# A change to a kernel

A Trainium2 kernel in Tile. Each change is traced through the code before it is run; then its result is given, and at the end why.

## The inputs

The reference program's inputs, by name, type and shape:

~~~text
L0_attn_x: float32 [8, 512, 128]
L0_attn_time_maa_x: float32 [1, 1, 128]
L0_attn_time_maa: float32 [4, 1, 1, 128]
L0_attn_time_maa_w1: float32 [128, 128]
L0_attn_time_maa_w2: float32 [4, 128, 32]
L0_attn_time_decay: float32 [1, 1, 128]
L0_attn_time_decay_w1: float32 [64, 128]
L0_attn_time_decay_w2: float32 [128, 64]
L0_attn_time_aaaaa: float32 [1, 1, 128]
L0_attn_time_aaa_w1: float32 [16, 128]
L0_attn_time_aaa_w2: float32 [128, 16]
L0_attn_time_kkk_w1: float32 [16, 128]
L0_attn_time_kkk_w2: float32 [128, 16]
L0_attn_gate_w1: float32 [128, 128]
L0_attn_gate_w2: float32 [128, 128]
L0_attn_time_misc_a: float32 [1, 1, 128]
L0_attn_ma_w1: float32 [16, 128]
L0_attn_ma_w2: float32 [128, 16]
L0_attn_time_misc_k: float32 [1, 1, 128]
L0_attn_mk_w1: float32 [16, 128]
L0_attn_mk_w2: float32 [128, 16]
L0_attn_receptance: float32 [128, 128]
L0_attn_key_w: float32 [128, 128]
L0_attn_value: float32 [128, 128]
L0_attn_output: float32 [128, 128]
L0_attn_ln_w: float32 [128]
L0_attn_ln_b: float32 [128]
L0_attn_time_faaaa: float32 [128]
L0_ffn_Wr: float32 [48, 128]
L0_ffn_W1: float32 [48, 4, 128, 128]
L0_ffn_b1: float32 [48, 4, 128]
L0_ffn_W2: float32 [48, 4, 128, 32]
L0_ffn_b2: float32 [48, 4, 32]
L1_attn_Wq: float32 [256, 128]
L1_attn_Wk: float32 [256, 128]
L1_attn_Wv: float32 [128, 128]
L1_attn_Wo: float32 [128, 128]
L1_ffn_Wg: float32 [128, 8]
L1_ffn_W1: float32 [8, 128, 512]
L1_ffn_b1: float32 [8, 512]
L1_ffn_W2: float32 [8, 512, 128]
L1_ffn_b2: float32 [8, 128]
L2_attn_qkv_w: float32 [128, 384]
L2_attn_qkv_b: float32 [384]
L2_attn_out_w: float32 [128, 128]
L2_attn_out_b: float32 [128]
L2_attn_g_attn: float32 [128]
L2_attn_b_attn: float32 [128]
L2_attn_g1: float32 [128]
L2_attn_b1: float32 [128]
L2_attn_g2: float32 [128]
L2_attn_b2: float32 [128]
L2_attn_w_ctx: float32 [128, 128]
L2_attn_w_x: float32 [128, 128]
L2_attn_b_inl: float32 [128]
L2_attn_ff_w1: float32 [128, 512]
L2_attn_ff_b1: float32 [512]
L2_attn_ff_w2: float32 [512, 128]
L2_attn_ff_b2: float32 [128]
L2_ffn_w1_w: float32 [512, 128]
L2_ffn_w1_s: float32 [512]
L2_ffn_w2_w: float32 [512, 128]
L2_ffn_w2_s: float32 [512]
L2_ffn_h1_w: float32 [512, 512]
L2_ffn_h1_s: float32 [512]
L2_ffn_h2_w: float32 [512, 512]
L2_ffn_h2_s: float32 [512]
L2_ffn_w3_w: float32 [128, 512]
L2_ffn_w3_s: float32 [128]
L3_attn_W_in: float32 [128, 812]
L3_attn_W_out: float32 [256, 128]
L3_attn_dt_bias: float32 [4]
L3_attn_B_bias: float32 [4, 128]
L3_attn_C_bias: float32 [4, 128]
L3_attn_B_norm_w: float32 [128]
L3_attn_C_norm_w: float32 [128]
L3_attn_D: float32 [4]
L3_ffn_Wq: float32 [128, 128]
L3_ffn_Wk: float32 [128, 128]
L3_ffn_Wv: float32 [128, 128]
L3_ffn_Wo: float32 [128, 128]
L3_ffn_Wff: float32 [128, 128]
~~~

## The kernel

This version passes the check below. Parts that the changes do not touch are left out, as marked.

~~~python
# ... lines 1 to 4 stand in the diff
from concourse import mybir
from concourse.masks import make_identity
F32 = mybir.dt.float32
BF16 = mybir.dt.bfloat16
I32 = mybir.dt.int32
U32 = mybir.dt.uint32
AF = mybir.ActivationFunctionType
ALU = mybir.AluOpType
AX = mybir.AxisListType
PSUM = bass.MemoryType.PSUM
DRAM = bass.MemoryType.DRAM
P = 128
B = 8
T = 512
C = 128
N = B * T
NT = N // P
JT = T // P
H = 16
LAG = 2
E0, CAP0 = 48, 128
E1, CAP1 = 8, 1024
FF1 = 512
NEG = -1.0e30
class Pack:
    def __init__(self):
        self.parts, self.at, self.n = [], {}, 0
    def add(self, name, a, row=0):
        assert a.ndim == 2 and row + a.shape[0] <= P
        self.parts.append((a, row, self.n))
        self.at[name] = (row, a.shape[0], self.n, a.shape[1])
        self.n += a.shape[1]
    def array(self):
        out = np.zeros((P, self.n), np.float32)
        for a, row, col in self.parts:
            out[row : row + a.shape[0], col : col + a.shape[1]] = a
        return out
class Consts:
    def __init__(self, tile_, at):
        self.t, self.at = tile_, at
    def __getitem__(self, name):
        row, rows, col, cols = self.at[name]
        return self.t[row : row + rows, col : col + cols]
def rows(v):
    return np.tile(np.asarray(v).reshape(1, -1), (P, 1))
def col(v):
    return np.asarray(v).reshape(-1, 1)
def bc(ap, axis, n):
    a = ap.unsqueeze(axis)
    shape = list(a.shape)
    shape[axis] = n
    return a.to_broadcast(shape)
class Kern:
    def __init__(self, ctx, tc):
        self.ctx, self.tc, self.nc = ctx, tc, tc.nc
        nc = self.nc
        self.pers = ctx.enter_context(tc.tile_pool(name="pers", bufs=1))
        self.ps = None
        self.dram = ctx.enter_context(tc.tile_pool(name="dram", bufs=1, space=DRAM))
        self.ident = self.pers.tile([P, P], F32, name="ident")
        make_identity(nc, self.ident)
        self.ones = self.pers.tile([P, P], F32, name="ones")
        nc.gpsimd.memset(self.ones, 1.0)
        self.n_evac = 0
    @contextmanager
    def banks(self, name, **bufs):
        with self.tc.tile_pool(name=name, bufs=1, space=PSUM) as pool:
            old, self.ps = self.ps, (pool, bufs)
            yield
            self.ps = old
    def psum(self, tag, shape):
        pool, bufs = self.ps
        return pool.tile(list(shape), F32, tag=tag, name=tag, bufs=bufs[tag])
    def pa(self, shape=(P, 512)):
        return self.psum("pa", shape)
    def pf(self, shape=(P, 512)):
        return self.psum("pf", shape)
    def pu(self, n):
        return self.psum("pu", (P, n, 512))
    def evac(self, out, in_):
        self.n_evac += 1
        if self.n_evac % 2:
            self.nc.scalar.copy(out, in_)
        else:
            self.nc.vector.tensor_copy(out, in_)
    def load_consts(self, pool, ap, at, name):
        t = pool.tile([P, ap.shape[1]], F32, name=name)
        self.nc.sync.dma_start(t, ap)
        return Consts(t, at)
# ... lines 94 to 97 left out
    def layernorm(self, pool, x, xn, eps, nt=NT, group=8):
        nc = self.nc
        s1 = pool.tile([P, nt], F32, name="ln_s1")
        ss = pool.tile([P, nt], F32, name="ln_ss")
        for g in range(0, nt, group):
# ... lines 103 to 106 left out
            sq = pool.tile([P, group, C], F32, name="ln_sq")
# ... lines 108 to 110 left out
        nc.scalar.activation(std, ss, AF.Sqrt, bias=eps, scale=1.0 / C)
# ... lines 112 to 115 left out
    def to_features(self, src, dst, nt=NT, scale=None, bias=None):
        nc = self.nc
        for g in range(0, nt, 4):
            ps = self.psum("pa" if "pa" in self.ps[1] else "pf", (P, 4, P))
            for i in range(4):
                nc.tensor.transpose(ps[:, i, :], src[:, g + i, :], self.ident)
            out = dst[:, g * P : (g + 4) * P]
            flat = ps.rearrange("p a b -> p (a b)")
            if scale is not None:
                nc.vector.tensor_scalar(out, flat, scale, bias, ALU.mult, ALU.add)
            else:
                self.evac(out, flat)
    def combine(self, pool, x, s, f_dram=None, f=None, x_dram=None):
        nc = self.nc
        G = 8
# ... lines 131 to 145 left out
    def causal(self, a, n=None, src=None):
        pattern = [[1, P]] if n is None else [[0, n], [1, P]]
        self.nc.gpsimd.affine_select(
            a, a if src is None else src, pattern, ALU.is_ge, 0.0, base=0, channel_multiplier=-1
        )
    def score(self, kT, qT, g, i0, n_heads, c0, m, q0, pu, stop=True):
        for i in range(n_heads):
            r = slice((i0 + i) * 32, (i0 + i) * 32 + 32)
            self.nc.tensor.matmul(
                pu[:, i, 0:m], kT[r, g, c0 : c0 + P], qT[r, g, q0 : q0 + m], start=True, stop=stop
            )
    def weigh(self, po, va, at_, i0, n_heads, q0, first, last):
        m = T - q0
        for i in range(n_heads):
            o = slice((i0 + i) * 32, (i0 + i) * 32 + 32)
            self.nc.tensor.matmul(
                po[o, q0:], va[:, i, :], at_[:, i, 0:m], start=first, stop=last
            )
    def normalize(self, pool, out, po, count=None, more=None):
        nc = self.nc
        oT = pool.tile([P, T], F32, name="oT_n")
        self.evac(oT, po)
        ps = self.pf((P, JT, P))
        for qt in range(JT):
# ... lines 170 to 172 left out
        den = pool.tile([P, JT, 4], F32, name="den")
# ... lines 174 to 183 left out
    def padded_values(self, pool, name, ones):
        bufs = [pool.tile([P, JT, H, 32], F32, name=f"{name}{i}") for i in range(2)]
        for t in bufs:
            self.nc.gpsimd.memset(t, 0.0)
            if ones:
                self.nc.gpsimd.memset(t[:, :, :, 8:9], 1.0)
        return bufs
    def project(self, pool, src, w, out, bias=None):
        nc = self.nc
        sT = pool.tile([P, JT * P], F32, name="proj_t")
        self.to_features(src, sT, nt=JT)
        ps = self.pf((P, JT, C))
        for i in range(JT):
            if bias is not None:
                nc.tensor.matmul(ps[:, i, :], self.ones[0:1, :], bias, start=True, stop=False)
            nc.tensor.matmul(ps[:, i, :], sT[:, i * P : (i + 1) * P], w, start=bias is None, stop=True)
        self.evac(out, ps)
        return sT
    def zero_dram(self, pool, d):
        z = pool.tile([P, 8, C], F32, name="zeros")
# ... lines 204 to 220 left out
    one = np.zeros((P, 1), np.float32)
    one[96] = 1.0
    p.add("wa_one", one)
    w2 = np.zeros((P, 3 * C), np.float32)
# ... lines 225 to 227 left out
    w2[96] = np.concatenate([g("time_decay").ravel(), g("time_aaaaa").ravel(), g("time_misc_a").ravel()])
# ... lines 229 to 233 left out
    one = np.zeros((64, 1), np.float32)
    one[48] = 1.0
    p.add("k_one", one)
    w2 = np.zeros((64, 2 * C), np.float32)
# ... lines 238 to 255 left out
def layer0(k, x, A, at):
# ... lines 257 to 260 left out
    with ExitStack() as ctx:
        ctx.enter_context(k.banks("l0p", pa=5, pf=3))
        pool = lambda name, bufs=1, **kw: ctx.enter_context(tc.tile_pool(name=name, bufs=bufs, **kw))
        cp = pool("l0c")
        cn = k.load_consts(cp, A["c0"], at, "c0")
        xT = cp.tile([P, B, T + 1], F32, name="xT0")
# ... lines 267 to 275 left out
        fp = pool("l0f", 1)
# ... lines 277 to 279 left out
        own = cp.tile([P, 4, C], F32, name="own0")
        for i, n in enumerate(("receptance", "key_w", "key_w", "value")):
            nc.gpsimd.tensor_copy(own[:, i, :], cn[n])
        def front(jt):
            G = fp.tile([P, B, C], F32, name="Gt", bufs=2)
            F = {n: fp.tile([P, B, C], F32, name=n) for n in ("Rt", "EWt", "Kt", "Vt", "KNt", "Bt")}
# ... lines 286 to 369 left out
        with tc.tile_pool(name="l0a", bufs=2) as tp, tc.tile_pool(name="l0a1", bufs=1) as tp1:
# ... lines 371 to 427 left out
        ep = pool("l0e", 2)
        bp = pool("l0b", 1)
        up = pool("l0u", 2)
# ... lines 431 to 493 left out
        for jt in range(JT):
            G, KE, S = ready
# ... lines 496 to 546 left out
                oT = bp.tile([P, 4, P], F32, name="oT")
# ... lines 548 to 555 left out
    with tc.tile_pool(name="l0z", bufs=2) as zp:
        k.combine(zp, x, x, f_dram=f_d, x_dram=x_tok)
def heads32(w, n):
    out = np.zeros((w.shape[0], 4, 4, 32), np.float32)
    out[:, :, :, :n] = w.reshape(w.shape[0], 4, 4, n)
    return out.reshape(w.shape[0], 4 * P)
# ... lines 562 to 578 left out
def choose1(k, cn, xT, idx, gate):
    nc, tc = k.nc, k.tc
    M = E1 * NT
    with tc.tile_pool(name="ch", bufs=1) as pool, tc.tile_pool(name="ch2", bufs=2) as pool2:
        tl = lambda name, shape, dt=F32: pool.tile([P, *shape], dt, name=name)
        ps = k.pf((P, NT, E1))
# ... lines 585 to 622 left out
        ps = k.pf()
# ... lines 624 to 654 left out
        ps = k.pf((P, E1, 2, 8))
# ... lines 656 to 665 left out
def layer1(k, x, A, at):
# ... lines 667 to 669 left out
    with ExitStack() as ctx:
        ctx.enter_context(k.banks("l1p", pu=3, pf=2))
        pool = lambda name, bufs=1, **kw: ctx.enter_context(tc.tile_pool(name=name, bufs=bufs, **kw))
        cp = pool("l1c")
        cn = k.load_consts(cp, A["c1"], at, "c1")
        xT = cp.tile([P, N], F32, name="xT1")
        s = cp.tile([P, NT, C], F32, name="s1")
        idx = cp.tile([P, E1, 8], I32, name="idx1")
        gate = cp.tile([P, E1, 8], F32, name="gate1")
        va2 = k.padded_values(cp, "va1", True)
        with tc.tile_pool(name="l1a", bufs=2) as tp, tc.tile_pool(name="l1a1", bufs=1) as tp1:
# ... lines 681 to 690 left out
        wp, ep, qp, sp, yp = (
            work.enter_context(tc.tile_pool(name="l1" + n, bufs=bufs))
            for n, bufs in (("w", 2), ("e", 2), ("q", 2), ("s", LAG + 2), ("y", 2))
        )
        def experts():
            for e in range(E1):
# ... lines 697 to 727 left out
                po = k.pu(2)
# ... lines 729 to 746 left out
        qk, vals = {}, {}
        def project_qk(b, g):
            if g == 0:
                qk[b] = qp.tile([P, 4, T], F32, name="qT"), qp.tile([P, 4, T], F32, name="kT")
            ps = k.pu(2)
            for i, w in enumerate(("Wq", "Wk")):
                nc.tensor.matmul(
                    ps[:, i, :], cn[w][:, g * P : (g + 1) * P], xT[:, b * T : (b + 1) * T], start=True, stop=True
                )
            nc.scalar.copy(qk[b][0][:, g, :], ps[:, 0, :])
            nc.vector.tensor_copy(qk[b][1][:, g, :], ps[:, 1, :])
        def values(b):
            va = va2[b % 2]
# ... lines 760 to 762 left out
            for j in range(JT):
                t0 = (b * JT + j) * P
                nc.tensor.matmul(pv[:, j, :], xT[:, t0 : t0 + P], cn["Wv"], start=True, stop=True)
# ... lines 766 to 768 left out
            for qt in range(JT):
                for kc in range(qt + 1):
                    nc.tensor.matmul(
                        ph[:, qt, :], k.half_causal if kc == qt else k.half, V[:, kc, :],
                        start=(kc == 0), stop=(kc == qt),
                    )
            nc.vector.tensor_copy(hb, ph)
            yb = yp.tile([P, JT, C], F32, name="yb1")
            vals[b] = va, hb, yb
        units = [(b, g, kc) for b in range(B) for g in range(4) for kc in range(JT)]
        held, po = {}, {}
        def sums(u):
            b, g, kc = units[u]
            va, hb, yb = vals[b]
            if kc == 0:
                po[0] = k.pf()
            k.weigh(po[0], va[:, kc, g * 4 : g * 4 + 4], held.pop(u), 0, 4, kc * P, kc == 0, kc == JT - 1)
            if kc < JT - 1:
                return
            gs = slice(g * 32, g * 32 + 32)
            k.normalize(yp, yb[:, :, gs], po[0], k.half_count, hb[:, :, gs])
            if g == 3:
                k.project(yp, yb, cn["Wo"], s[:, b * JT : (b + 1) * JT, :])
        side = experts()
        values(0)
        for g in range(4):
            project_qk(0, g)
        for u, (b, g, kc) in enumerate(units):
            qT, kT = qk[b]
            m = T - kc * P
            at_ = held[u] = sp.tile([P, 4, T], F32, name="at1")
            pairs = [(i, k.pu(2)) for i in (0, 2)]
            for i, pu in pairs:
                k.score(kT, qT, g, i, 2, kc * P, m, kc * P, pu)
            for i, pu in pairs:
                nc.scalar.activation(
                    at_[:, i : i + 2, 0:m], pu[:, :, 0:m], AF.Square, bias=k.rsqrt2, scale=32.0**-0.5
                )
            k.causal(at_[:, :, 0:P], 4)
            if u >= LAG:
                sums(u - LAG)
            if u % 2:
                next(side, None)
            if b + 1 < B and kc == 2:
                project_qk(b + 1, g)
            if b + 1 < B and (g, kc) == (3, 0):
                values(b + 1)
        for u in range(len(units) - LAG, len(units)):
            sums(u)
        for _ in side:
            pass
        work.close()
        zp = pool("l1z", 2)
# ... lines 822 to 849 stand in the diff
    q = Pack()
    for n in ("w1", "w2"):
        q.add(n, f(n + "_w").T)
    for n in ("h1", "h2", "w3"):
        m = f(n + "_w").T
        q.add(n, m.reshape(4, P, m.shape[1]).transpose(1, 0, 2).reshape(P, -1))
    for n in ("w1_s", "w2_s", "h1_s", "h2_s"):
# ... lines 857 to 1085 stand in the diff
ROUND = 1.5 * 2.0**23
NPAR = 44
def pack3(i):
    g = lambda n: np.asarray(i["L3_attn_" + n])
    w = g("W_in")
    p = Pack()
    p.add("zx", w[:, 0:512])
    p.add("bcp", w[:, 512:812])
    p.add("trap", w[:, 776:780])
    p.add("WbT", w[:, 512:640].T)
    p.add("WcT", w[:, 640:768].T)
    p.add("W_out", g("W_out").reshape(2, P, C).transpose(1, 0, 2).reshape(P, 2 * C))
    p.add("dt_bias", rows(g("dt_bias")))
    p.add("D", rows(g("D")))
    p.add("nw", rows(np.concatenate([g("B_norm_w"), g("C_norm_w")])))
    p.add("nwT", np.stack([g("B_norm_w"), g("C_norm_w")], 1))
    p.add("kq", rows(np.concatenate([g("B_bias").ravel(), g("C_bias").ravel()])))
    p.add("kqT", np.concatenate([g("B_bias").reshape(HM, C), g("C_bias").reshape(HM, C)]).T)
    f = lambda n: np.asarray(i["L3_ffn_" + n])
    q = Pack()
    for n in ("Wq", "Wk", "Wv", "Wff"):
        q.add(n, f(n))
    mask = np.zeros((P, 4), np.float32)
    wo = np.zeros((4, 4, 32, C), np.float32)
    for v in range(4):
        for s in range(4):
            mask[s * 32 + v * 8 : s * 32 + v * 8 + 8, v] = 1.0
            wo[v, s, 0:8] = f("Wo")[(4 * s + v) * 8 : (4 * s + v) * 8 + 8]
    q.add("own", mask)
    q.add("Wo", wo.reshape(4, P, C).transpose(1, 0, 2).reshape(P, 4 * C))
    return (p.at, q.at), {"c3": p.array(), "f3": q.array()}
def softplus(nc, pool, x):
    shape = list(x.shape)
    tl = lambda name: pool.tile(shape, F32, name=name)
    e, z, q, p = tl("sp_e"), tl("sp_z"), tl("sp_q"), tl("sp_p")
    nc.scalar.activation(e, x, AF.Abs)
    nc.scalar.activation(e, e, AF.Exp, scale=-1.0)
    nc.vector.tensor_scalar(z, e, 2.0, None, ALU.add)
    nc.vector.reciprocal(z, z)
# ... lines 1125 to 1132 left out
class Layer3:
    def __init__(self, k, ctx, x, A, at, out):
# ... lines 1135 to 1137 left out
        cp = self.pool("c")
        self.cn = k.load_consts(cp, A["c3"], at[0], "c3")
        self.fn = k.load_consts(cp, A["f3"], at[1], "f3")
        cn = self.cn
# ... lines 1142 to 1145 left out
        ps = k.pa()
# ... lines 1147 to 1154 left out
        self.own = cp.tile([P, 4], F32, name="own3")
        nc.vector.tensor_scalar(self.own, self.fn["own"], float(C) ** -0.5, None, ALU.mult)
        self.va2 = [cp.tile([P, JT, C + 24], F32, name=f"va3{i}") for i in range(2)]
        for t in self.va2:
            nc.gpsimd.memset(t, 0.0)
        self.sp2 = self.pool("p", 2)
        self.tp = self.pool("t", 2)
        self.ap = self.pool("a", 1)
        self.mp = self.pool("m", 2)
        self.ep = self.pool("e", LAG + 2)
        self.q = {}
    def layernorm(self, x, xn):
        k, nc = self.k, self.k.nc
        s1 = self.sp2.tile([P, JT], F32, name="s1")
        nc.vector.tensor_reduce(s1, x, AX.X, ALU.add)
        nc.vector.tensor_scalar(s1, s1, 1.0 / C, None, ALU.mult)
        nc.vector.tensor_tensor(xn, x, bc(s1, 2, C), ALU.subtract)
        r = self.rms(xn, JT, 1e-5)
        nc.vector.tensor_tensor(xn, xn, bc(r, 2, C), ALU.mult)
    def rms(self, x, n, eps, floor=False):
        nc = self.k.nc
        sq = self.tp.tile([P, n, C], F32, name="sq", bufs=1)
        nc.scalar.activation(sq, x, AF.Square)
        ss = self.sp2.tile([P, n], F32, name="ss")
        nc.vector.tensor_reduce(ss, sq, AX.X, ALU.add)
        if floor:
            nc.vector.tensor_scalar(ss, ss, eps * eps, None, ALU.max)
        else:
            nc.vector.tensor_scalar(ss, ss, 1.0 / C, eps, ALU.mult, ALU.add)
        r = self.sp2.tile([P, n], F32, name="rs")
        nc.gpsimd.tensor_tensor(r, ss, self.k.minus_half.to_broadcast([P, n]), ALU.pow)
        return r
    def begin(self, b):
        k, nc, cn, fn, tp = self.k, self.k.nc, self.cn, self.fn, self.tp
        bt = slice(b * JT, (b + 1) * JT)
        xn = tp.tile([P, JT, C], F32, name="xn3", bufs=1)
        self.layernorm(self.x[:, bt, :], xn)
        yield
        xT = tp.tile([P, T + 1], F32, name="xT3")
        nc.gpsimd.memset(xT[:, T:], 0.0)
        k.to_features(xn, xT, nt=JT)
        yield
        q = self.q[b] = {"xT": xT}
        q["qT"] = tp.tile([P, 4, T], F32, name="qT3")
        q["kT"] = tp.tile([P, T], F32, name="kT3")
        q["V"] = tp.tile([P, JT, C], F32, name="V3")
        ps = k.pa()
        nc.tensor.matmul(ps, fn["Wk"], xT[:, 0:T], start=True, stop=True)
        nc.scalar.copy(q["kT"], ps)
        ps = k.pa()
        nc.tensor.matmul(ps, fn["Wq"], xT[:, 0:T], start=True, stop=True)
        for v in range(4):
            if v % 2:
                nc.vector.tensor_scalar(q["qT"][:, v, :], ps, self.own[:, v : v + 1], None, ALU.mult)
# ... lines 1209 to 1211 left out
        ps = k.pa((P, JT, C))
        for jt in range(JT):
            nc.tensor.matmul(ps[:, jt, :], xT[:, jt * P : (jt + 1) * P], fn["Wv"], start=True, stop=True)
        k.evac(q["V"], ps)
        q["oT"] = tp.tile([P, 4, T], F32, name="oT3", bufs=1)
# ... lines 1217 to 1220 left out
        k, nc, cn, tp, ap = self.k, self.k.nc, self.cn, self.tp, self.ap
        xT = q["xT"]
# ... lines 1223 to 1242 left out
        sp = sm("sp3", 2, JT, HM)
# ... lines 1244 to 1249 left out
        src = ad.rearrange("p j h n -> p j (h n)")
# ... lines 1251 to 1257 left out
        ps = k.pa((P, 3, JT * HM))
# ... lines 1259 to 1284 left out
        W = JT * HM * NA
        ps = k.pa((P, JT, HM * NA))
        nc.tensor.matmul(ps, k.upto, src, start=True, stop=False)
# ... lines 1288 to 1302 left out
        of = lambda a: a.rearrange("p j h n -> p (j h n)")
        nc.scalar.activation(of(sin), t, AF.Sin)
        nc.scalar.activation(n, t, AF.Sin, scale=0.5)
# ... lines 1306 to 1310 left out
        k, nc, cn, mp, q = self.k, self.k.nc, self.cn, self.mp, self.q[b]
        v, xT = q["v"], q["xT"]
        tl = lambda name, *shape: mp.tile([P, *shape], F32, name=name)
        ps = k.pa()
# ... lines 1315 to 1321 left out
        bias = cn["kq"].rearrange("p (a h n) -> p a h n", a=2, h=HM)
# ... lines 1323 to 1331 left out
        ps = k.pa((P, HM, P))
# ... lines 1333 to 1355 left out
        ps = k.pa((P, HM, P))
# ... lines 1357 to 1372 left out
        py = k.pa((P, 2, HM, HP))
# ... lines 1374 to 1385 left out
        ps = k.pa((P, 2, P))
# ... lines 1387 to 1392 left out
        g, kc = divmod(u, JT)
        va = self.va2[b % 2]
        E, sm = q["held"].pop(u)
        heads = lambda a: a.rearrange("p (i v d) -> p i v d", v=4, d=8)[:, :, g, :]
# ... lines 1397 to 1400 left out
        po = q["po"][g]
# ... lines 1402 to 1410 left out
        g, kc = divmod(u, JT)
# ... lines 1412 to 1418 left out
        for n, pu in enumerate(pus):
            r = slice((i0 + n) * 32, (i0 + n) * 32 + 32)
            nc.tensor.matmul(pu, q["kT"][r, kc * P : (kc + 1) * P], q["qT"][r, g, :], start=True, stop=True)
        for n, pu in enumerate(pus):
# ... lines 1423 to 1426 left out
        k, nc, cn, fn, tp, q = self.k, self.k.nc, self.cn, self.fn, self.tp, self.q.pop(b)
        s = tp.tile([P, JT, C], F32, name="s3", bufs=1)
        ps = k.pa((P, JT, C))
# ... lines 1430 to 1438 left out
        ps = k.pa((P, JT, C))
        for qt in range(JT):
# ... lines 1441 to 1452 left out
        k.to_features(z, zT, nt=JT)
        yield
        f = tp.tile([P, JT, C], F32, name="f3", bufs=1)
        ps = k.pa((P, JT, C))
# ... lines 1457 to 1462 left out
        th = tp.tile([P, JT, C], F32, name="th3", bufs=1)
        nc.scalar.activation(th, f, AF.Tanh, scale=0.5)
        nc.vector.scalar_tensor_tensor(th, th, 1.0, f, ALU.add, ALU.mult)
        nc.vector.scalar_tensor_tensor(th, th, 0.25, s, ALU.mult, ALU.mult)
        bt = slice(b * JT, (b + 1) * JT)
# ... lines 1468 to 1470 left out
def layer3(k, x, A, at):
    with ExitStack() as ctx:
        ctx.enter_context(k.banks("l3p", pu=5, pf=1, pa=2))
        L = Layer3(k, ctx, x, A, at, k.out)
        ctx.enter_context(k.tc.manual_schedule(engines={mybir.EngineType.PE}))
        for _ in L.begin(0):
            pass
        U = 4 * JT
        HEAD = 4
# ... lines 1480 to 1513 left out
    k.eps5 = k.eps_tile(1e-5, "eps5")
    k.eps_gn = k.eps_tile(0.00064, "eps_gn")
    k.rsqrt2 = k.eps_tile(0.5**0.5, "rsqrt2")
    k.minus_half = k.eps_tile(-0.5, "minus_half")
# ... lines 1518 to 1580 left out
~~~

## The check

Each version is built for the chip and then run in the instruction-level simulator with its race detector on. The run must end, and the outputs must be finite and agree with the reference within bounds. A version can fail by a data race, a semaphore race, a deadlock, NaN or inf, wrong values, a read of memory that it has not written, or a refusal by the build. The simulator fills memory that was never written with NaN and refuses most reads of bytes that still belong to an earlier tile. Tile gives a tile its slot at its first write; tiles of one tag take their slots in the order in which the code first writes them, while other ready work may be reordered; a deadlock over slots is found when the kernel is built.

## Change 1, to the kernel above

~~~diff
--- before.py
+++ after.py
@@ -1,4 +1,5 @@
 from contextlib import ExitStack, contextmanager
+from itertools import chain
 import numpy as np
 import concourse.bass as bass
 import concourse.tile as tile
@@ -822,28 +823,35 @@
         k.combine(zp, x, s, f_dram=f_d)
 FF2 = 512
 ITERS = 8
-def bias32(v, n, fill=0.0):
-    out = np.zeros((4, 32, 4), np.float32)
-    out[:, :n, :] = v.reshape(4, 4, n).transpose(1, 2, 0)
-    out[:, n, :] = fill
-    return out.reshape(P, 4)
+def strips2(w):
+    out = np.zeros((w.shape[0], 2, 4, 32), np.float32)
+    out[:, :, :, :16] = w.reshape(w.shape[0], 2, 4, 16)
+    return out.reshape(w.shape[0], 2 * P)
 def pack2(i):
     g = lambda n: np.asarray(i["L2_attn_" + n])
     w, b = g("qkv_w"), g("qkv_b")
     p = Pack()
-    p.add("Wq", heads32(w[:, 0:C], 8))
-    p.add("Wk", heads32(w[:, C : 2 * C], 8))
+    p.add("Wq", strips2(w[:, 0:C]))
+    p.add("Wk", strips2(w[:, C : 2 * C]))
     p.add("Wv", w[:, 2 * C :])
-    p.add("bq", bias32(b[0:C], 8))
-    p.add("bk", bias32(b[C : 2 * C], 8, -1.0))
+    one = np.zeros((4, 32, 2), np.float32)
+    for v in range(2):
+        one[:, v * 8 : v * 8 + 8, v] = 1.0
+    one = one.reshape(P, 2)
+    p.add("own", one)
+    bq, bk = (strips2(b[None, n * C : (n + 1) * C]).reshape(2, P).T for n in range(2))
+    p.add("bq", np.stack([np.where(one[:, v] > 0, bq[:, t], 0.0) for t in range(2) for v in range(2)], 1))
+    bk = bk.copy()
+    bk[16::32] = -1.0
+    p.add("bk", bk)
     p.add("bv", rows(b[2 * C :]))
     for n in ("out_w", "w_ctx", "w_x", "ff_w1"):
         p.add(n, g(n))
-    p.add("out_b", g("out_b").reshape(1, C))
+    p.add("out_b", rows(g("out_b")))
     p.add("out_bc", col(g("out_b")))
     p.add("ff_w2", g("ff_w2").reshape(4, P, C).transpose(1, 0, 2).reshape(P, 4 * C))
     p.add("ff_b1", g("ff_b1").reshape(4, P).T)
-    p.add("ff_b2", g("ff_b2").reshape(1, C))
+    p.add("ff_b2", rows(g("ff_b2")))
     for n in ("g_attn", "b_attn", "g1", "b1", "g2", "b2", "b_inl"):
         p.add(n, col(g(n)))
     f = lambda n: np.asarray(i["L2_ffn_" + n])
@@ -857,229 +865,314 @@
         q.add(n, f(n).reshape(4, P).T)
     q.add("w3_s", rows(f("w3_s")))
     return (p.at, q.at), {"c2": p.array(), "f2": q.array()}
-def ffn2(k, A, at, xn, f):
-    nc, tc = k.nc, k.tc
-    with ExitStack() as ctx:
-        fp = ctx.enter_context(tc.tile_pool(name="l2f", bufs=1))
-        cn = k.load_consts(fp, A["f2"], at, "f2")
-        tp = ctx.enter_context(tc.tile_pool(name="l2t", bufs=2))
-        def hidden(src, w, scale, dst):
+class BySequence:
+    def layernorm(self, x, xn):
+        nc = self.k.nc
+        s1 = self.sp2.tile([P, JT], F32, name="s1")
+        nc.vector.tensor_reduce(s1, x, AX.X, ALU.add)
+        nc.vector.tensor_scalar(s1, s1, 1.0 / C, None, ALU.mult)
+        nc.vector.tensor_tensor(xn, x, bc(s1, 2, C), ALU.subtract)
+        r, v = self.rms(xn, JT, 1e-5)
+        nc.vector.tensor_tensor(xn, xn, bc(r, 2, C), ALU.mult)
+        return r, v
+    def power(self, v):
+        r = self.sp2.tile(list(v.shape), F32, name="rs")
+        self.k.nc.gpsimd.tensor_tensor(r, v, self.k.minus_half.to_broadcast(list(v.shape)), ALU.pow)
+        return r
+    def rms(self, x, n, eps, floor=False):
+        nc = self.k.nc
+        sq = self.tp.tile([P, n, C], F32, name="sq", bufs=1)
+        nc.scalar.activation(sq, x, AF.Square)
+        ss = self.sp2.tile([P, n], F32, name="ss")
+        nc.vector.tensor_reduce(ss, sq, AX.X, ALU.add)
+        if floor:
+            nc.vector.tensor_scalar(ss, ss, eps * eps, None, ALU.max)
+        else:
+            nc.vector.tensor_scalar(ss, ss, 1.0 / C, eps, ALU.mult, ALU.add)
+        return self.power(ss), ss
+class Layer2(BySequence):
+    def __init__(self, k, ctx, x, A, at):
+        self.k, self.x = k, x
+        nc, tc = k.nc, k.tc
+        pool = lambda name, bufs=1: ctx.enter_context(tc.tile_pool(name="l2" + name, bufs=bufs))
+        cp = pool("c")
+        self.cn = cn = k.load_consts(cp, A["c2"], at[0], "c2")
+        self.fn = fn = k.load_consts(cp, A["f2"], at[1], "f2")
+        self.half_s = cp.tile([P, 4], F32, name="half_s")
+        nc.vector.tensor_scalar(self.half_s, fn["w1_s"], 0.5, None, ALU.mult)
+        self.both_s = cp.tile([P, 4], F32, name="both_s")
+        nc.vector.tensor_tensor(self.both_s, self.half_s, fn["w2_s"], ALU.mult)
+        self.out_bc = cp.tile([P, 1], F32, name="out_bc")
+        nc.vector.tensor_scalar(self.out_bc, cn["out_bc"], 100.0, None, ALU.mult)
+        self.g1 = cp.tile([P, 2], F32, name="g1_2")
+        nc.vector.tensor_scalar(self.g1[:, 0:1], cn["g1"], 100.0, None, ALU.mult)
+        nc.vector.tensor_scalar(self.g1[:, 1:2], cn["b1"], 100.0, None, ALU.mult)
+        self.va2 = [cp.tile([P, JT, H * 9 + 23], F32, name=f"va2{i}") for i in range(2)]
+        for t in self.va2:
+            nc.gpsimd.memset(t, 0.0)
+            nc.gpsimd.memset(self.by_head(t)[:, :, :, 8:9], 1.0)
+        self.mpad = [cp.tile([P, JT, P], F32, name=f"mpad{i}") for i in range(2)]
+        for t in self.mpad:
+            nc.gpsimd.memset(t, 0.0)
+        self.sp2 = pool("p", 2)
+        self.tp = pool("t", 2)
+        self.ep = pool("e", LAG + 2)
+        self.q = {}
+    @staticmethod
+    def by_head(va):
+        return va[:, :, 0 : H * 9].rearrange("p j (h d) -> p j h d", d=9)
+    def begin(self, b):
+        k, nc, cn, tp = self.k, self.k.nc, self.cn, self.tp
+        q = self.q[b] = {}
+        bt = slice(b * JT, (b + 1) * JT)
+        xn = q["xn"] = tp.tile([P, JT, C], F32, name="xn2", bufs=3)
+        r, v = self.layernorm(self.x[:, bt, :], xn)
+        w = self.sp2.tile([P, JT], F32, name="w2")
+        nc.vector.tensor_scalar(w, v, -1e-5, None, ALU.add)
+        nc.vector.tensor_tensor(w, w, r, ALU.mult)
+        nc.vector.tensor_tensor(w, w, r, ALU.mult)
+        nc.vector.tensor_scalar(w, w, 1e-5, None, ALU.add)
+        r = self.power(w)
+        h = tp.tile([P, JT, C], F32, name="h2", bufs=1)
+        nc.vector.tensor_tensor(h, xn, bc(r, 2, C), ALU.mult)
+        yield
+        q["xT"] = tp.tile([P, T], F32, name="xT2", bufs=1)
+        k.to_features(xn, q["xT"], nt=JT)
+        yield
+        xa = tp.tile([P, T], F32, name="xa2", bufs=1)
+        k.to_features(h, xa, nt=JT, scale=cn["g_attn"], bias=cn["b_attn"])
+        nc.gpsimd.tensor_tensor(xn, xn, bc(cn["out_b"], 1, JT), ALU.add)
+        yield
+        q["qT"] = tp.tile([P, 4, T], F32, name="qT2")
+        q["kT"] = tp.tile([P, 2, T], F32, name="kT2")
+        for t in range(2):
+            ts = slice(t * P, (t + 1) * P)
+            ps = k.pa()
+            nc.tensor.matmul(ps, cn["Wk"][:, ts], xa, start=True, stop=True)
+            nc.scalar.activation(q["kT"][:, t, :], ps, AF.Identity, bias=cn["bk"][:, t : t + 1])
+            ps = k.pa()
+            nc.tensor.matmul(ps, cn["Wq"][:, ts], xa, start=True, stop=True)
+            for v in range(2):
+                g = 2 * t + v
+                own, bq = cn["own"][:, v : v + 1], cn["bq"][:, g : g + 1]
+                if v:
+                    nc.vector.tensor_scalar(q["qT"][:, g, :], ps, own, bq, ALU.mult, ALU.add)
+                else:
+                    nc.scalar.activation(q["qT"][:, g, :], ps, AF.Identity, scale=own, bias=bq)
+            yield
+        ps = k.pa((P, JT, C))
+        for j in range(JT):
+            nc.tensor.matmul(ps[:, j, :], xa[:, j * P : (j + 1) * P], cn["Wv"], start=True, stop=True)
+        nc.vector.tensor_tensor(
+            self.by_head(self.va2[b % 2])[:, :, :, 0:8], ps.rearrange("p j (h d) -> p j h d", d=8),
+            bc(cn["bv"].rearrange("p (h d) -> p h d", d=8), 1, JT), ALU.add,
+        )
+        q["yb"] = tp.tile([P, JT, C], F32, name="yb2")
+        yield
+    def ffn(self, b):
+        k, nc, fn, tp = self.k, self.k.nc, self.fn, self.tp
+        q = self.q[b]
+        hid = lambda: tp.tile([P, 4, T], F32, name="hid2", bufs=3)
+        hA = hid()
+        for o in range(4):
+            os = slice(o * P, (o + 1) * P)
+            p1, p2 = k.pa(), k.pa()
+            nc.tensor.matmul(p1, fn["w1"][:, os], q["xT"], start=True, stop=True)
+            nc.tensor.matmul(p2, fn["w2"][:, os], q["xT"], start=True, stop=True)
+            th = tp.tile([P, T], F32, name="th2")
+            nc.scalar.activation(th, p1, AF.Tanh, scale=self.half_s[:, o : o + 1])
+            nc.vector.scalar_tensor_tensor(th, th, 1.0, p1, ALU.add, ALU.mult)
+            nc.vector.scalar_tensor_tensor(hA[:, o, :], p2, self.both_s[:, o : o + 1], th, ALU.mult, ALU.mult)
+            yield
+        for n in ("h1", "h2"):
+            src, hA = hA, hid()
             for o in range(4):
                 ps = k.pa()
                 for i in range(4):
                     c0 = i * FF2 + o * P
-                    nc.tensor.matmul(ps, w[:, c0 : c0 + P], src[:, i, :], start=(i == 0), stop=(i == 3))
-                nc.scalar.activation(dst[:, o, :], ps, AF.Gelu, scale=scale[:, o : o + 1])
-        hA = {}
-        def gated(b):
-            xT = tp.tile([P, T], F32, name="xT2")
-            k.to_features(xn[:, b * JT : (b + 1) * JT, :], xT, nt=JT)
-            hA[b] = tp.tile([P, 4, T], F32, name="hA2")
+                    nc.tensor.matmul(ps, fn[n][:, c0 : c0 + P], src[:, i, :], start=(i == 0), stop=(i == 3))
+                nc.scalar.activation(hA[:, o, :], ps, AF.Gelu, scale=fn[n + "_s"][:, o : o + 1])
+            yield
+        f = q["f"] = tp.tile([P, JT, C], F32, name="f2", bufs=3)
+        ps = k.pa((P, JT, C))
+        for j in range(JT):
+            for i in range(4):
+                nc.tensor.matmul(
+                    ps[:, j, :], hA[:, i, j * P : (j + 1) * P], fn["w3"][:, i * C : (i + 1) * C],
+                    start=(i == 0), stop=(i == 3),
+                )
+        nc.vector.tensor_tensor(f, ps, bc(fn["w3_s"], 1, JT), ALU.mult)
+        yield
+    def strip_scores(self, a, b, g, c0, m, q0, pu, i0, stop=True):
+        for n in range(2):
+            r = slice((i0 + n) * 32, (i0 + n) * 32 + 32)
+            self.k.nc.tensor.matmul(pu[:, n, 0:m], a[r, c0 : c0 + P], b[r, q0 : q0 + m], start=True, stop=stop)
+    def maxima(self, b, g, qt):
+        k, nc, q = self.k, self.k.nc, self.q[b]
+        qT, kT = q["qT"][:, g, :], q["kT"][:, g // 2, :]
+        m = (qt + 1) * P
+        pairs = [(i, k.pu(2)) for i in (0, 2)]
+        for i, pu in pairs:
+            self.strip_scores(qT, kT, g, qt * P, m, 0, pu, i, stop=False)
+        for i, pu in pairs:
+            for w in range(2):
+                nc.tensor.matmul(pu[:, w, qt * P : m], k.ident_b, k.neg_b, start=False, stop=True)
+        for i, pu in pairs:
+            top = self.mpad[g % 2][:, qt, :].rearrange("p (i c) -> p i c", c=32)
+            nc.vector.tensor_reduce(top[:, i : i + 2, 16], pu[:, :, 0:m], AX.X, ALU.max)
+    def put_maxima(self, b, g):
+        k, nc, qT = self.k, self.k.nc, self.q[b]["qT"][:, g, :]
+        ps = k.pa((P, JT, P))
+        for t in range(JT):
+            nc.tensor.transpose(ps[:, t, :], self.mpad[g % 2][:, t, :], k.ident)
+        nc.vector.tensor_tensor(qT, qT, ps.rearrange("p a b -> p (a b)"), ALU.add)
+    def weights(self, b, g, kc):
+        k, nc, q = self.k, self.k.nc, self.q[b]
+        m = T - kc * P
+        at_ = self.ep.tile([P, 4, T], F32, name="at2")
+        pairs = [(i, k.pu(2)) for i in (0, 2)]
+        for i, pu in pairs:
+            self.strip_scores(q["kT"][:, g // 2, :], q["qT"][:, g, :], g, kc * P, m, kc * P, pu, i)
+        for i, pu in pairs:
+            nc.scalar.activation(at_[:, i : i + 2, 0:m], pu[:, :, 0:m], AF.Exp, scale=8.0**-0.5)
+        k.causal(at_[:, :, 0:P], 4)
+        return at_
+    def sums(self, b, g, kc, at_):
+        k, nc, cn, tp, q = self.k, self.k.nc, self.cn, self.tp, self.q[b]
+        va = self.va2[b % 2]
+        if kc == 0:
+            q["po"] = k.pf()
+        po = q["po"]
+        heads = [8 * (g // 2) + 2 * i + g % 2 for i in range(4)]
+        for i, h in enumerate(heads):
+            nc.tensor.matmul(
+                po[i * 32 : i * 32 + 32, kc * P :], va[:, kc, h * 9 : h * 9 + 32], at_[:, i, 0 : T - kc * P],
+                start=(kc == 0), stop=(kc == JT - 1),
+            )
+        if kc == JT - 1:
+            q["oT"] = tp.tile([P, T], F32, name="oT2")
+            k.evac(q["oT"], po)
+    def group(self, b, g):
+        k, nc, cn, tp, q = self.k, self.k.nc, self.cn, self.tp, self.q[b]
+        oT = q["oT"]
+        ps = k.pa((P, JT, P))
+        for qt in range(JT):
+            nc.tensor.transpose(ps[:, qt, :], oT[:, qt * P : (qt + 1) * P], k.ident)
+        v = ps.rearrange("p t (h d) -> p t h d", d=32)
+        den = self.sp2.tile([P, JT, 4], F32, name="den2")
+        nc.vector.reciprocal(den, v[:, :, :, 8])
+        o = q["yb"].rearrange("p t (a i v d) -> p t a i v d", a=2, i=4, v=2)[:, :, g // 2, :, g % 2, :]
+        nc.vector.tensor_tensor(o, v[:, :, :, 0:8], bc(den, 3, 8), ALU.mult)
+        yield
+        if g < 3:
+            return
+        sT = tp.tile([P, T], F32, name="yT2", bufs=1)
+        k.to_features(q["yb"], sT, nt=JT)
+        yield
+        ps = k.pa((P, JT, C))
+        for j in range(JT):
+            nc.tensor.matmul(ps[:, j, :], sT[:, j * P : (j + 1) * P], cn["out_w"], start=True, stop=True)
+        nc.vector.tensor_tensor(q["xn"], q["xn"], ps, ALU.add)
+        ps = k.pa()
+        nc.tensor.matmul(ps, cn["out_w"], sT, start=True, stop=True)
+        q["ctx"] = tp.tile([P, T], F32, name="ctx2")
+        nc.scalar.activation(q["ctx"], ps, AF.Identity, bias=self.out_bc, scale=100.0)
+        yield
+    def rest(self, b):
+        k, nc, cn, tp, q = self.k, self.k.nc, self.cn, self.tp, self.q.pop(b)
+        xn = q["xn"]
+        h = tp.tile([P, JT, C], F32, name="hr2", bufs=1)
+        X = [tp.tile([P, T], F32, name=f"X2_{i}") for i in range(2)]
+        self.layernorm(xn, h)
+        yield
+        yield
+        k.to_features(h, X[0], nt=JT, scale=self.g1[:, 0:1], bias=self.g1[:, 1:2])
+        yield
+        for it in range(ITERS):
+            now, then = X[it % 2], X[1 - it % 2]
+            ps = k.pa()
+            nc.tensor.matmul(ps, cn["w_ctx"], q["ctx"], start=True, stop=False)
+            nc.tensor.matmul(ps, cn["w_x"], now, start=False, stop=True)
+            u = tp.tile([P, T], F32, name="u2")
+            nc.scalar.activation(u, ps, AF.Tanh, bias=cn["b_inl"], scale=0.01)
+            if it == 0:
+                nc.vector.scalar_tensor_tensor(then, now, 0.99, u, ALU.mult, ALU.add)
+            else:
+                nc.vector.scalar_tensor_tensor(then, then, -0.9 / 1.89, now, ALU.mult, ALU.add)
+                nc.vector.scalar_tensor_tensor(then, then, 1.89, u, ALU.mult, ALU.add)
+            yield
+        last, hT = X[ITERS % 2], X[1 - ITERS % 2]
+        ps = k.pa((P, JT, P))
+        for j in range(JT):
+            nc.tensor.transpose(ps[:, j, :], last[:, j * P : (j + 1) * P], k.ident)
+        nc.vector.scalar_tensor_tensor(xn, ps, 0.01, xn, ALU.mult, ALU.add)
+        self.layernorm(xn, h)
+        yield
+        yield
+        k.to_features(h, hT, nt=JT, scale=cn["g2"], bias=cn["b2"])
+        nc.gpsimd.tensor_tensor(xn, xn, bc(cn["ff_b2"], 1, JT), ALU.add)
+        yield
+        hid = tp.tile([P, 4, T], F32, name="hid2", bufs=3)
+        for o in range(4):
+            ps = k.pa()
+            nc.tensor.matmul(ps, cn["ff_w1"][:, o * P : (o + 1) * P], hT, start=True, stop=True)
+            nc.scalar.activation(hid[:, o, :], ps, AF.Gelu, bias=cn["ff_b1"][:, o : o + 1])
+        yield
+        ps = k.pa((P, JT, C))
+        for j in range(JT):
             for o in range(4):
-                os = slice(o * P, (o + 1) * P)
-                p1, p2 = k.pa(), k.pf()
-                nc.tensor.matmul(p1, cn["w1"][:, os], xT, start=True, stop=True)
-                nc.tensor.matmul(p2, cn["w2"][:, os], xT, start=True, stop=True)
-                sg = tp.tile([P, T], F32, name="sg2", bufs=3)
-                nc.scalar.activation(sg, p1, AF.Silu, scale=cn["w1_s"][:, o : o + 1])
-                nc.vector.scalar_tensor_tensor(
-                    hA[b][:, o, :], p2, cn["w2_s"][:, o : o + 1], sg, ALU.mult, ALU.mult
+                nc.tensor.matmul(
+                    ps[:, j, :], hid[:, o, j * P : (j + 1) * P], cn["ff_w2"][:, o * C : (o + 1) * C],
+                    start=(o == 0), stop=(o == 3),
                 )
-        gated(0)
-        for b in range(B):
-            if b + 1 < B:
-                gated(b + 1)
-            h1 = tp.tile([P, 4, T], F32, name="h1")
-            h2 = tp.tile([P, 4, T], F32, name="h2")
-            hidden(hA.pop(b), cn["h1"], cn["h1_s"], h1)
-            hidden(h1, cn["h2"], cn["h2_s"], h2)
-            ps = k.pf((P, JT, C))
-            for j in range(JT):
-                for i in range(4):
-                    nc.tensor.matmul(
-                        ps[:, j, :], h2[:, i, j * P : (j + 1) * P], cn["w3"][:, i * C : (i + 1) * C],
-                        start=(i == 0), stop=(i == 3),
-                    )
-            nc.vector.tensor_tensor(f[:, b * JT : (b + 1) * JT, :], ps, bc(cn["w3_s"], 1, JT), ALU.mult)
-def attention2(k, cn, xn, xT, ctxT):
-    nc, tc = k.nc, k.tc
+        nc.vector.tensor_tensor(xn, xn, ps, ALU.add)
+        f = q["f"]
+        th = tp.tile([P, JT, C], F32, name="th2")
+        nc.scalar.activation(th, f, AF.Tanh, scale=0.5)
+        nc.vector.scalar_tensor_tensor(th, th, 1.0, f, ALU.add, ALU.mult)
+        nc.vector.scalar_tensor_tensor(th, th, 0.5, xn, ALU.mult, ALU.mult)
+        x = self.x[:, b * JT : (b + 1) * JT, :]
+        nc.gpsimd.tensor_tensor(x, x, th, ALU.add)
+        yield
+def layer2(k, x, A, at):
     with ExitStack() as ctx:
-        pool = lambda name, bufs=1: ctx.enter_context(tc.tile_pool(name=name, bufs=bufs))
-        ap = pool("l2a")
-        va2 = k.padded_values(ap, "va2", True)
-        mpad = [ap.tile([P, JT, P], F32, name=f"mpad{i}") for i in range(2)]
-        for m in mpad:
-            nc.gpsimd.memset(m, 0.0)
-        out_bc = ap.tile([P, 1], F32, name="out_bc")
-        nc.vector.tensor_scalar(out_bc, cn["out_bc"], 100.0, None, ALU.mult)
-        qp = pool("l2q", 2)
-        sp = pool("l2s", LAG + 2)
-        yp = pool("l2y", 2)
-        qk, vals = {}, {}
-        def project_qk(b, g):
-            if g == 0:
-                qk[b] = qp.tile([P, 4, T], F32, name="qT2"), qp.tile([P, 4, T], F32, name="kT2")
-            ps = k.pu(2)
-            for i, n in enumerate("qk"):
-                nc.tensor.matmul(
-                    ps[:, i, :], cn["W" + n][:, g * P : (g + 1) * P], xT[:, b * T : (b + 1) * T],
-                    start=True, stop=True,
-                )
-            nc.scalar.activation(qk[b][0][:, g, :], ps[:, 0, :], AF.Identity, bias=cn["bq"][:, g : g + 1])
-            nc.vector.tensor_scalar(qk[b][1][:, g, :], ps[:, 1, :], cn["bk"][:, g : g + 1], None, ALU.add)
-        def values(b):
-            va = va2[b % 2]
-            ps = k.pf((P, JT, C))
-            for j in range(JT):
-                t0 = (b * JT + j) * P
-                nc.tensor.matmul(ps[:, j, :], xT[:, t0 : t0 + P], cn["Wv"], start=True, stop=True)
-            nc.vector.tensor_tensor(
-                va[:, :, :, 0:8], ps.rearrange("p j (h d) -> p j h d", d=8),
-                bc(cn["bv"].rearrange("p (h d) -> p h d", d=8), 1, JT), ALU.add,
-            )
-            vals[b] = va, yp.tile([P, JT, C], F32, name="yb2")
-        def maxima(b, g, qt):
-            qT, kT = qk[b]
-            m = (qt + 1) * P
-            pairs = [(i, k.pu(2)) for i in (0, 2)]
-            for i, pu in pairs:
-                k.score(qT, kT, g, i, 2, qt * P, m, 0, pu, stop=False)
-            for i, pu in pairs:
-                for w in range(2):
-                    nc.tensor.matmul(pu[:, w, qt * P : m], k.ident_b, k.neg_b, start=False, stop=True)
-            for i, pu in pairs:
-                top = mpad[g % 2][:, qt, :].rearrange("p (i c) -> p i c", c=32)
-                nc.vector.tensor_reduce(top[:, i : i + 2, 8], pu[:, :, 0:m], AX.X, ALU.max)
-            if qt == JT - 1:
-                ps = k.pf((P, JT, P))
-                for t in range(JT):
-                    nc.tensor.transpose(ps[:, t, :], mpad[g % 2][:, t, :], k.ident)
-                nc.vector.tensor_tensor(
-                    qT[:, g, :], qT[:, g, :], ps.rearrange("p a b -> p (a b)"), ALU.add
-                )
-        def weights(b, g, kc):
-            qT, kT = qk[b]
-            m = T - kc * P
-            at_ = sp.tile([P, 4, T], F32, name="at2")
-            pairs = [(i, k.pu(2)) for i in (0, 2)]
-            for i, pu in pairs:
-                k.score(kT, qT, g, i, 2, kc * P, m, kc * P, pu)
-            for i, pu in pairs:
-                nc.scalar.activation(at_[:, i : i + 2, 0:m], pu[:, :, 0:m], AF.Exp, scale=8.0**-0.5)
-            k.causal(at_[:, :, 0:P], 4)
-            return at_
-        def sums(u):
-            b, g, kc = units[u]
-            va, yb = vals[b]
-            if kc == 0:
-                po[0] = k.pf()
-            k.weigh(po[0], va[:, kc, g * 4 : g * 4 + 4], held.pop(u), 0, 4, kc * P, kc == 0, kc == JT - 1)
-            if kc < JT - 1:
-                return
-            k.normalize(yp, yb[:, :, g * 32 : g * 32 + 32], po[0])
-            if g < 3:
-                return
-            o = yp.tile([P, JT, C], F32, name="o2")
-            sT = k.project(yp, yb, cn["out_w"], o, cn["out_b"])
-            bt = slice(b * JT, (b + 1) * JT)
-            nc.gpsimd.tensor_tensor(xn[:, bt, :], xn[:, bt, :], o, ALU.add)
-            ps = k.pf()
-            nc.tensor.matmul(ps, cn["out_w"], sT, start=True, stop=True)
-            nc.scalar.activation(ctxT[:, b * T : (b + 1) * T], ps, AF.Identity, bias=out_bc, scale=100.0)
+        ctx.enter_context(k.banks("l2p", pu=2, pf=1, pa=3))
+        L = Layer2(k, ctx, x, A, at)
         units = [(b, g, kc) for b in range(B) for g in range(4) for kc in range(JT)]
-        held, po = {}, {}
-        values(0)
-        for g in range(4):
-            project_qk(0, g)
+        held = {}
+        ctx.enter_context(k.tc.manual_schedule(engines={mybir.EngineType.PE}))
+        for _ in L.begin(0):
+            pass
         for qt in range(JT):
-            maxima(0, 0, qt)
-        for u, (b, g, kc) in enumerate(units):
-            held[u] = weights(b, g, kc)
+            L.maxima(0, 0, qt)
+        for _ in L.ffn(0):
+            pass
+        L.put_maxima(0, 0)
+        U = 4 * JT
+        front = back = iter(())
+        for u in range(len(units) + LAG):
+            b, n = divmod(u, U)
+            if u < len(units):
+                held[u] = L.weights(*units[u])
+            next(back, None)
+            if n == 1 and b + 1 < B:
+                front = chain(L.begin(b + 1), L.ffn(b + 1))
+            next(front, None)
             if u + JT < len(units):
-                maxima(*units[u + JT])
+                mb, g, qt = units[u + JT]
+                L.maxima(mb, g, qt)
+            next(front, None)
             if u >= LAG:
-                sums(u - LAG)
-            if b + 1 < B and kc == 1:
-                project_qk(b + 1, g)
-            if b + 1 < B and (g, kc) == (3, 0):
-                values(b + 1)
-        for u in range(len(units) - LAG, len(units)):
-            sums(u)
-def layer2(k, x, A, at):
-    nc, tc = k.nc, k.tc
-    with tc.tile_pool(name="l2c", bufs=1) as cp:
-        xn = cp.tile([P, NT, C], F32, name="xn2")
-        f = cp.tile([P, NT, C], F32, name="f2o")
-        xT = cp.tile([P, N], F32, name="xaT2")
-        cn = k.load_consts(cp, A["c2"], at[0], "c2")
-        ctxT = cp.tile([P, N], F32, name="ctxT2")
-        with k.banks("l2p", pa=5, pf=3):
-            with tc.tile_pool(name="l2n", bufs=2) as tp, tc.tile_pool(name="l2n1", bufs=1) as tp1:
-                k.layernorm(tp, x, xn, k.eps5)
-                h = tp1.tile([P, NT, C], F32, name="hn2")
-                k.layernorm(tp, xn, h, k.eps5)
-                k.to_features(h, xT, scale=cn["g_attn"], bias=cn["b_attn"])
-            ffn2(k, A, at[1], xn, f)
-        with k.banks("l2q", pu=3, pf=2):
-            attention2(k, cn, xn, xT, ctxT)
-        with (
-            k.banks("l2r", pa=5, pf=3),
-            tc.tile_pool(name="l2r", bufs=1) as rp,
-            tc.tile_pool(name="l2rt", bufs=2) as tp,
-            tc.tile_pool(name="l2ru", bufs=4) as up,
-        ):
-            g1 = rp.tile([P, 2], F32, name="g1_2")
-            nc.vector.tensor_scalar(g1[:, 0:1], cn["g1"], 100.0, None, ALU.mult)
-            nc.vector.tensor_scalar(g1[:, 1:2], cn["b1"], 100.0, None, ALU.mult)
-            h = rp.tile([P, NT, C], F32, name="h2n")
-            X = [rp.tile([P, N], F32, name=f"X2_{i}") for i in range(2)]
-            k.layernorm(tp, xn, h, k.eps5)
-            k.to_features(h, X[0], scale=g1[:, 0:1], bias=g1[:, 1:2])
-            for it in range(ITERS):
-                now, then = X[it % 2], X[1 - it % 2]
-                for b in range(B):
-                    tk = slice(b * T, (b + 1) * T)
-                    ps = k.pa()
-                    nc.tensor.matmul(ps, cn["w_ctx"], ctxT[:, tk], start=True, stop=False)
-                    nc.tensor.matmul(ps, cn["w_x"], now[:, tk], start=False, stop=True)
-                    u = up.tile([P, T], F32, name="u2")
-                    nc.scalar.activation(u, ps, AF.Tanh, bias=cn["b_inl"], scale=0.01)
-                    if it == 0:
-                        nc.vector.scalar_tensor_tensor(then[:, tk], now[:, tk], 0.99, u, ALU.mult, ALU.add)
-                    else:
-                        nc.vector.scalar_tensor_tensor(
-                            then[:, tk], then[:, tk], -0.9 / 1.89, now[:, tk], ALU.mult, ALU.add
-                        )
-                        nc.vector.scalar_tensor_tensor(then[:, tk], then[:, tk], 1.89, u, ALU.mult, ALU.add)
-            last, hT = X[ITERS % 2], X[1 - ITERS % 2]
-            for b in range(B):
-                bt = slice(b * JT, (b + 1) * JT)
-                ps = k.pa((P, JT, P))
-                for j in range(JT):
-                    nc.tensor.transpose(ps[:, j, :], last[:, (b * JT + j) * P : (b * JT + j + 1) * P], k.ident)
-                nc.vector.scalar_tensor_tensor(xn[:, bt, :], ps, 0.01, xn[:, bt, :], ALU.mult, ALU.add)
-            k.layernorm(tp, xn, h, k.eps5)
-            k.to_features(h, hT, scale=cn["g2"], bias=cn["b2"])
-            for b in range(B):
-                hid = tp.tile([P, 4, T], F32, name="hid2")
-                for o in range(4):
-                    ps = k.pa()
-                    nc.tensor.matmul(
-                        ps, cn["ff_w1"][:, o * P : (o + 1) * P], hT[:, b * T : (b + 1) * T], start=True, stop=True
-                    )
-                    nc.scalar.activation(hid[:, o, :], ps, AF.Gelu, bias=cn["ff_b1"][:, o : o + 1])
-                ps = k.pf((P, JT, C))
-                for j in range(JT):
-                    nc.tensor.matmul(ps[:, j, :], k.ones[0:1, :], cn["ff_b2"], start=True, stop=False)
-                    for o in range(4):
-                        nc.tensor.matmul(
-                            ps[:, j, :], hid[:, o, j * P : (j + 1) * P], cn["ff_w2"][:, o * C : (o + 1) * C],
-                            start=False, stop=(o == 3),
-                        )
-                bt = slice(b * JT, (b + 1) * JT)
-                nc.vector.tensor_tensor(xn[:, bt, :], xn[:, bt, :], ps, ALU.add)
-        with tc.tile_pool(name="l2z", bufs=2) as zp:
-            k.combine(zp, x, xn, f=f)
+                wb, g, kc = units[u - LAG]
+                L.sums(wb, g, kc, held.pop(u - LAG))
+                if kc == JT - 1:
+                    back = chain(L.group(wb, g), back)
+                    if g == 3:
+                        back = chain(back, L.rest(wb))
+            if u % JT == JT - 1 and u + 1 < len(units):
+                L.put_maxima(*units[u + 1][0:2])
+        for _ in back:
+            pass
 HM, HP = 4, 64
 NA = 32
 TWO_PI = (6.28125, 0.0019350051879882812, 3.0199159819567e-07)
~~~

### Trace

1. The diff in order.
 - Import of `chain`.
 - `bias32` becomes `strips2`: two heads per 32-row strip, two strip tiles.
 - `pack2`: `Wq`, `Wk` shrink to 256 columns; new `own` [128,2], `bq` [128,4], `bk` [128,2]; `out_b` and `ff_b2` become row-replicated [128,128].
 - `ffn2` and `attention2` are removed. `BySequence` (layernorm, power, rms) and `Layer2` come in, with pools `c`, `p` (2), `t` (2), `e` (4). Tags include `xn2` (3), `f2` (3), `hid2` (3), `ctx2`, `oT2`, `yb2` (2 each), `xT2`, `h2`, `hr2` (1).
 - `layer2`: banks pu=2 of two banks, pf=1, pa=3; `manual_schedule` on PE; generators `front` and `back` stepped inside the unit loop.

2. Packing. `strips2` maps head 8t+2i+v to tile t, strip i, rows v*8 to v*8+7; `heads = [8 * (g // 2) + 2 * i + g % 2 ...]` with g=2t+v agrees. `bq` is stacked t-major, v-minor, so column 2t+v is g. Row 16 of each strip: the weight columns are zero and `own` and `bq` are zero there, so qT row 16 is 0; `bk[16::32] = -1.0` makes kT row 16 equal to -1. `put_maxima` adds the maximum at row i*32+16, because `top[:, i : i + 2, 16]` fills column 16 of each 32. Score minus maximum results, which agrees.

3. Does any operand run out of its tile? `va2` rows are 16*9+23 = 167 wide and head 15 reads 135 to 167, exactly the end. The 23 spare columns are covered by the whole-tile memset. Output rows 9 to 31 of a strip hold other heads' products, and `group` reads only 0 to 8. Closed.

4. Engines and PSUM. The gpsimd instructions touch only SBUF tiles, `xn`, `x`, `ss` and `at_` among them. Each vector instruction with a PSUM input has one: `scalar_tensor_tensor(hA, p2, both_s, th)` reads p2 only, and the one before it reads p1 only. The Trainium skill's PSUM page allows one. Banks: 2*2+1+3 = 8, exactly all. A maxima pair opens its groups with `stop=False` in separate banks (512 fp32 each), so no group clears another's bits.

5. Second normalization: v = var+eps, so (v-1e-5)*r*r is the mean square of xn, and adding 1e-5 and `power` gives the factor. This agrees. `rs` has two slots, and the first is last read before the second `power` is needed twice over. Closed.

6. Maxima order. `maxima(b, g, qt)` for unit u+4 runs in trip u; `put_maxima` of the next group runs at u%4==3, after all four. For batch b+1, group 0 at n=12 needs qT(b+1): `front` starts at n=1 with 6 yields in `begin` and two steps per trip, so it is built by n=3. Closed.

7. SBUF, roughly per partition: constants about 33 KiB, pool `t` about 100, `e` 32, `va2` and `mpad` about 9, x 16. That is about 190 against about 208 usable. No refusal follows.

8. Slots of the per-sequence tiles: does `back` keep pace? `back` is stepped by the single `next(back, None)` per trip, 16 per sequence. Yields queued per sequence: `group` gives 1 for g=0,1,2 and 3 for g=3, that is 6; `rest` gives 3 up to the features, 8 in the ITERS loop, 2 after the layernorm, 1 after features, 1 after hid, 1 at the end, that is 16. The total of 22 against 16 steps means `back` falls behind.

9. By hand. `sums` reaches kc=3 at u=5, 9, 13, 17. At u=17 `back` becomes group(0,3) then rest(0). Trips 18, 19, 20 run group(0,3). Trip 21 runs rest(0) yield 1. At u=21 group(1,0) goes in front: trip 22. Trips 23, 24, 25 give yields 2, 3, 4; trip 26 is a group; 27 to 29 give 5, 6, 7; trip 30 is a group; 31, 32, 33 give 8, 9, 10. Trips 34 to 36 are group(1,3), trip 37 yield 11, trip 38 a group, 39 to 41 yields 12 to 14, trip 42 a group, 43 and 44 yields 15 and 16. So rest(0) ends at u=44.

10. Who holds `xn2` then? `xn = q["xn"] = tp.tile(..., name="xn2", bufs=3)` is first written in `begin`. begin(0) runs before the loop; begin(1) starts at u=1, begin(2) at u=17, begin(3) at u=33 (n==1, b=2). The slots are filled by sequences 0, 1 and 2. The last access to xn(0) is in the final segment of rest(0): `nc.vector.scalar_tensor_tensor(th, th, 0.5, xn, ALU.mult, ALU.mult)`, emitted in trip 44. Xn(1) and xn(2) end later still. So at u=33 the subtraction that first writes xn(3) must wait for an instruction emitted at u=44.

11. Could the scheduler simply delay that write? On Vector, Scalar and Pool other ready work can go ahead. The question is what PE does. `manual_schedule(engines={mybir.EngineType.PE})` is in force, and its name and its sole argument indicate that PE keeps the order written. The second `next(front, None)` of trip 33 runs `k.to_features(xn, q["xT"], nt=JT)`, whose `nc.tensor.transpose` reads xn(3). All later PE work stands behind it: the `w_ctx`/`w_x` matmuls of the last ITERS trip (trip 37), the transposes of `last`, the `ff_w1` and `ff_w2` matmuls of trips 43 and 44.

12. The cycle: xn(3) needs the slot of xn(0); that needs the last read in rest(0), after `nc.vector.tensor_tensor(xn, xn, ps, ALU.add)` on the `ff_w2` product; that product is on PE behind the transposes of xn(3); those need xn(3) written. Each link is a data or slot dependency except PE order, which the manual schedule fixes. Even with no groups in front, trips 21 to 32 would give only 12 of 16 yields, so the miscount of one group cannot undo it.

13. Other tags, briefly. `f2` has 3 slots and f(3) is written after xn(3), so it meets the same lag. `ctx2`(2) is written at trip 52, and ctx(0)'s last reader is emitted at trip 37, so without the block this first reuse would hold. `oT2` is read in the trip after its evacuation. These come after the first block.

14. Weighing: packing, bounds, PSUM and maxima order hold. The `xn2` ring of three against a `back` queue that finishes rest(0) eleven trips after begin(3) closes a cycle with the fixed PE order, on every schedule that respects it. The forecast is a slot deadlock found when the kernel is built; the remaining doubt is whether the manual schedule truly pins PE to written order.

Verdict before the run: it deadlocks (chance of passing: 9 in 100).

### Result

The version deadlocked.

~~~text
DeadlockException: Deadlock detected!
Tile xn2_13379 (needed by I-13383, InstTensorTensor from kernel.py::874) is waiting for a slot of tag 'xn2' (without tag= or offset=, a tile's tag is its name) of pool 'l2t' (bufs=3); all of that tag's slots are held by xn2_11767, xn2_12015, xn2_12647.
If the tiles on a line above must be live at the same time, raise bufs= for their tag or give some of them another tag.
  line 1670, in kernel: with tile.TileContext(nc) as tc:
~~~

## Trying a fix

Steps 8 to 12 found this fault: xn2_13379, needed by I-13383, waits for the fourth sequence's slot while xn2_11767, xn2_12015 and xn2_12647 hold bufs=3. A larger ring would only postpone the growing lag; `back` needs at least 22 steps per 16 trips, as does the `f2` ring.

~~~diff
--- before.py
+++ after.py
@@ -1162,4 +1162,5 @@
                 mb, g, qt = units[u + JT]
                 L.maxima(mb, g, qt)
+            next(back, None)
             next(front, None)
             if u >= LAG:
~~~

Two steps per trip give 32 against 22, so rest(0) ends in trip 28, before begin(3) at trip 33. At most three `xn2` tiles are then live, and three `f2` tiles: f(2) is written in trip 26. The `hid2` and `ctx2` rings also fit in written order, and no space is added. The remaining risk is a numerical or SBUF fault that the deadlock hid. Chance of passing: 88 in 100.

The patched version passed the check.

The run confirms that the patched version builds, ends and agrees with the reference, in the check and not on a chip. The patch cures the fault: two steps per trip let `rest(0)` finish in trip 28, before begin(3). It gives up some spread: `rest` work lies closer together, and `back` is empty in part of each period. A doubled first `next(back, None)` is another place, not run. Three statements of the try need correction. `f(2)` is first written in trip 23, the thirteenth step of a `front` that starts in trip 17, not in trip 26; three `f2` tiles still suffice. A larger ring would do more than postpone the lag, because the loop has only eight sequences: by the same count, without the patch, `rest(0)`, `rest(1)` and `rest(2)` end in trips 44, 71 and 95, so five `xn2` slots would fit in written order, which was not run. That `f2` needs the same 22 steps is not shown.

## Why change 1 failed

A slot comes free only after the last use of its tile, so with a ring of three, where neither of the next two tiles comes free earlier, no use of a tile may wait for the first write of the third tile after it. Here the last read of xn(0), in trip 44, does wait for xn(3), which begin(3) first writes in trip 33. A fixed TensorE order makes it wait, if `manual_schedule` supplies one. The order of first writes within a tag makes it wait in any case: `sq` has `bufs=1`, its tile in begin(3) is computed from xn(3), and the `sq` of the second layernorm in rest(0), in trip 39, comes after it and feeds the last read of xn(0). Before the change, `xn2` was one [P, NT, C] tile for the whole layer, with no slot to wait for.

On a chip. The build stops while the instructions are being ordered, so no program exists and nothing reaches a chip.

The trace in hindsight. The forecast was right. Steps 8 to 12 hold and decided it: the count of steps, the two trips and the cycle through the TensorE order. Step 11 took the meaning of `manual_schedule` from its "name and its sole argument"; the deadlock and the patched version's pass fit that reading, though the message does not mention it. Steps 11 and 14 let the forecast hang on that reading and missed the `sq` tag, whose order of first writes closes the cycle without it. The message settles the tag and the full ring. Step 13's remark that `f2` meets the same lag was not run alone.

To carry over. When generators stepped a fixed number of times per loop trip share a tile ring with the main loop, count the steps queued against the steps given per period, and compare the trip of a slot's last read with the trip of its next first write. Where the read comes later, look for an order, of an engine or of a tag's first writes, that makes the read wait for that write.
